# Rescheduling the cold-table transposes, their read-outs and the dense half of layer one across the prologue and the tile loop

A Trainium2 kernel in raw Bass, reviewed for correctness before it was run.

## The reference

~~~python
import numpy as np
import jax
import jax.numpy as jnp
def _softmax(x, axis=-1):
    return jax.nn.softmax(x, axis=axis)
def _gelu(x):
    return jax.nn.gelu(x, approximate=True)
def _silu(x):
    return jax.nn.silu(x)
def _sigmoid(x):
    return jax.nn.sigmoid(x)
def _layernorm(x, axis=-1, eps=1e-05):
    m = jnp.mean(x, axis=axis, keepdims=True)
    v = jnp.var(x, axis=axis, keepdims=True)
    return (x - m) / jnp.sqrt(v + eps)
def _scatter_add(tgt, idx, src, axis=0):
    return tgt.at[idx].add(src)
def _segment_sum(src, seg, n):
    return jax.ops.segment_sum(src, seg, n)
kernel_name = 'mk_dlrm_tower_d1_rec_r8_2349a2'
def setup_inputs(seed: int=0):
    np.random.seed(seed)
    _w = jnp.asarray
    def _rec_inputs():
        import jax
        import jax.numpy as jnp
        _tk = jax.random.key(seed)
        ids = jnp.stack([jax.random.randint(jax.random.fold_in(_tk, 200 + f), (512,), 0, v, jnp.int32) for f, v in enumerate([125000, 12500, 1250, 1250, 12500, 1000, 1000, 1000, 1250, 12500, 12500, 1250, 12500, 12500, 1250, 12500, 1000, 1250, 12500, 1000, 1250, 1250, 1250, 1250, 1000, 1250])], axis=1)
        tbl_0 = 0.05 * jax.random.normal(jax.random.fold_in(_tk, 500 + 0), (125000, 128), jnp.float32)
        tbl_1 = 0.05 * jax.random.normal(jax.random.fold_in(_tk, 500 + 1), (12500, 128), jnp.float32)
        tbl_2 = 0.05 * jax.random.normal(jax.random.fold_in(_tk, 500 + 2), (1250, 128), jnp.float32)
        tbl_3 = 0.05 * jax.random.normal(jax.random.fold_in(_tk, 500 + 3), (1250, 128), jnp.float32)
        tbl_4 = 0.05 * jax.random.normal(jax.random.fold_in(_tk, 500 + 4), (12500, 128), jnp.float32)
        tbl_5 = 0.05 * jax.random.normal(jax.random.fold_in(_tk, 500 + 5), (1000, 128), jnp.float32)
        tbl_6 = 0.05 * jax.random.normal(jax.random.fold_in(_tk, 500 + 6), (1000, 128), jnp.float32)
        tbl_7 = 0.05 * jax.random.normal(jax.random.fold_in(_tk, 500 + 7), (1000, 128), jnp.float32)
        tbl_8 = 0.05 * jax.random.normal(jax.random.fold_in(_tk, 500 + 8), (1250, 128), jnp.float32)
        tbl_9 = 0.05 * jax.random.normal(jax.random.fold_in(_tk, 500 + 9), (12500, 128), jnp.float32)
        tbl_10 = 0.05 * jax.random.normal(jax.random.fold_in(_tk, 500 + 10), (12500, 128), jnp.float32)
        tbl_11 = 0.05 * jax.random.normal(jax.random.fold_in(_tk, 500 + 11), (1250, 128), jnp.float32)
        tbl_12 = 0.05 * jax.random.normal(jax.random.fold_in(_tk, 500 + 12), (12500, 128), jnp.float32)
        tbl_13 = 0.05 * jax.random.normal(jax.random.fold_in(_tk, 500 + 13), (12500, 128), jnp.float32)
        tbl_14 = 0.05 * jax.random.normal(jax.random.fold_in(_tk, 500 + 14), (1250, 128), jnp.float32)
        tbl_15 = 0.05 * jax.random.normal(jax.random.fold_in(_tk, 500 + 15), (12500, 128), jnp.float32)
        tbl_16 = 0.05 * jax.random.normal(jax.random.fold_in(_tk, 500 + 16), (1000, 128), jnp.float32)
        tbl_17 = 0.05 * jax.random.normal(jax.random.fold_in(_tk, 500 + 17), (1250, 128), jnp.float32)
        tbl_18 = 0.05 * jax.random.normal(jax.random.fold_in(_tk, 500 + 18), (12500, 128), jnp.float32)
        tbl_19 = 0.05 * jax.random.normal(jax.random.fold_in(_tk, 500 + 19), (1000, 128), jnp.float32)
        tbl_20 = 0.05 * jax.random.normal(jax.random.fold_in(_tk, 500 + 20), (1250, 128), jnp.float32)
        tbl_21 = 0.05 * jax.random.normal(jax.random.fold_in(_tk, 500 + 21), (1250, 128), jnp.float32)
        tbl_22 = 0.05 * jax.random.normal(jax.random.fold_in(_tk, 500 + 22), (1250, 128), jnp.float32)
        tbl_23 = 0.05 * jax.random.normal(jax.random.fold_in(_tk, 500 + 23), (1250, 128), jnp.float32)
        tbl_24 = 0.05 * jax.random.normal(jax.random.fold_in(_tk, 500 + 24), (1000, 128), jnp.float32)
        tbl_25 = 0.05 * jax.random.normal(jax.random.fold_in(_tk, 500 + 25), (1250, 128), jnp.float32)
        _rk = jax.random.fold_in(_tk, 7)
        r_dense_features = -0.000520686 + 1.00062 * jax.random.normal(jax.random.fold_in(_rk, 101), (512, 128), jnp.float32)
        W_top1 = 0.0405887 * jax.random.normal(jax.random.fold_in(_tk, 801), (607, 512), jnp.float32)
        W_top2 = 0.0441942 * jax.random.normal(jax.random.fold_in(_tk, 802), (512, 256), jnp.float32)
        W_top3 = 0.0625 * jax.random.normal(jax.random.fold_in(_tk, 803), (256, 1), jnp.float32)
        b_top1 = jnp.zeros((512,), jnp.float32)
        b_top2 = jnp.zeros((256,), jnp.float32)
        return (r_dense_features, ids, tbl_0, tbl_1, tbl_2, tbl_3, tbl_4, tbl_5, tbl_6, tbl_7, tbl_8, tbl_9, tbl_10, tbl_11, tbl_12, tbl_13, tbl_14, tbl_15, tbl_16, tbl_17, tbl_18, tbl_19, tbl_20, tbl_21, tbl_22, tbl_23, tbl_24, tbl_25, W_top1, b_top1, W_top2, b_top2, W_top3)
    r_dense_features, ids, tbl_0, tbl_1, tbl_2, tbl_3, tbl_4, tbl_5, tbl_6, tbl_7, tbl_8, tbl_9, tbl_10, tbl_11, tbl_12, tbl_13, tbl_14, tbl_15, tbl_16, tbl_17, tbl_18, tbl_19, tbl_20, tbl_21, tbl_22, tbl_23, tbl_24, tbl_25, W_top1, b_top1, W_top2, b_top2, W_top3 = _rec_inputs()
    def _L0_rec_setup():
        import jax, jax.numpy as jnp
        import numpy as np
        B, F, D = (2048, 26, 128)
        key = jax.random.key(seed)
        k1, k2 = jax.random.split(key)
        dense_features = jax.random.normal(k1, (B, D), dtype=jnp.float32)
        sparse_values = jax.random.normal(k2, (B, F, D), dtype=jnp.float32)
        return {'dense_features': dense_features, 'sparse_values': sparse_values}
    _L0_rec_all = _L0_rec_setup()
    _L0_rec_in = {k: v for k, v in _L0_rec_all.items() if k in ()}
    del _L0_rec_all
    return {'r_dense_features': r_dense_features, 'ids': ids, 'tbl_0': tbl_0, 'tbl_1': tbl_1, 'tbl_2': tbl_2, 'tbl_3': tbl_3, 'tbl_4': tbl_4, 'tbl_5': tbl_5, 'tbl_6': tbl_6, 'tbl_7': tbl_7, 'tbl_8': tbl_8, 'tbl_9': tbl_9, 'tbl_10': tbl_10, 'tbl_11': tbl_11, 'tbl_12': tbl_12, 'tbl_13': tbl_13, 'tbl_14': tbl_14, 'tbl_15': tbl_15, 'tbl_16': tbl_16, 'tbl_17': tbl_17, 'tbl_18': tbl_18, 'tbl_19': tbl_19, 'tbl_20': tbl_20, 'tbl_21': tbl_21, 'tbl_22': tbl_22, 'tbl_23': tbl_23, 'tbl_24': tbl_24, 'tbl_25': tbl_25, 'W_top1': W_top1, 'b_top1': b_top1, 'W_top2': W_top2, 'b_top2': b_top2, 'W_top3': W_top3}
def reference(r_dense_features, ids, tbl_0, tbl_1, tbl_2, tbl_3, tbl_4, tbl_5, tbl_6, tbl_7, tbl_8, tbl_9, tbl_10, tbl_11, tbl_12, tbl_13, tbl_14, tbl_15, tbl_16, tbl_17, tbl_18, tbl_19, tbl_20, tbl_21, tbl_22, tbl_23, tbl_24, tbl_25, W_top1, b_top1, W_top2, b_top2, W_top3):
    import jax
    import jax.numpy as jnp
    def _L0_rec_ref(dense_features, sparse_values):
        import jax, jax.numpy as jnp
        import numpy as np
        B, F, D = (2048, 26, 128)
        sd = jnp.einsum('bfd,bd->bf', sparse_values, dense_features)
        ss = jnp.einsum('bfd,bgd->bfg', sparse_values, sparse_values)
        iu, ju = jnp.triu_indices(F, k=1)
        pairs = ss[:, iu, ju]
        return jnp.concatenate([dense_features, sd, pairs], axis=1)
    e = jnp.stack([tbl_0[ids[:, 0]], tbl_1[ids[:, 1]], tbl_2[ids[:, 2]], tbl_3[ids[:, 3]], tbl_4[ids[:, 4]], tbl_5[ids[:, 5]], tbl_6[ids[:, 6]], tbl_7[ids[:, 7]], tbl_8[ids[:, 8]], tbl_9[ids[:, 9]], tbl_10[ids[:, 10]], tbl_11[ids[:, 11]], tbl_12[ids[:, 12]], tbl_13[ids[:, 13]], tbl_14[ids[:, 14]], tbl_15[ids[:, 15]], tbl_16[ids[:, 16]], tbl_17[ids[:, 17]], tbl_18[ids[:, 18]], tbl_19[ids[:, 19]], tbl_20[ids[:, 20]], tbl_21[ids[:, 21]], tbl_22[ids[:, 22]], tbl_23[ids[:, 23]], tbl_24[ids[:, 24]], tbl_25[ids[:, 25]]], axis=1)
    z = _L0_rec_ref(r_dense_features, e)
    z = z.reshape(z.shape[0], -1)
    h = jnp.concatenate([z, r_dense_features], axis=1)
    h = jnp.maximum(h @ W_top1 + b_top1, 0.0)
    h = jnp.maximum(h @ W_top2 + b_top2, 0.0)
    y = h @ W_top3
    return y
_drawn_inputs = setup_inputs
def setup_inputs(seed=0):
    import zlib
    import numpy as np
    out = dict(_drawn_inputs(seed))
    spreads = {'b_top1': (0.0, 0.1), 'b_top2': (0.0, 0.1)}
    factors = {}
    for name, (base, spread) in spreads.items():
        noise = np.random.default_rng([zlib.crc32(name.encode()), seed]).standard_normal(out[name].shape)
        drawn = base * np.exp(spread * noise) if base else spread * noise
        out[name] = jnp.asarray(drawn.astype(out[name].dtype))
    for name, factor in factors.items():
        out[name] = (out[name] * factor).astype(out[name].dtype)
    return out
~~~

## The kernel before

This version passed the check below.

~~~python
from contextlib import ExitStack
import concourse.bass as bass
from concourse import mybir
F32 = mybir.dt.float32
F32R = mybir.dt.float32r
I32 = mybir.dt.int32
ALU = mybir.AluOpType
ACT = mybir.ActivationFunctionType
P = 128
BATCH, D, FIELDS = 512, 128, 26
H1, H2 = 512, 256
TILES = BATCH // P
SLOTS = FIELDS + 1
PITCH = 32
QUADS = P // PITCH
STEPS = -(-FIELDS // QUADS)
OC1, OC2 = H1 // P, H2 // P
HOT_ROWS = 1000
HOT = [5, 6, 7, 16, 19]
NHOT = len(HOT)
KT = 8
KP = HOT_ROWS // KT
KP_A = KP // 16 * 16
KS_ACT = [[4, 5, 6] if i % 2 == 0 else [4, 5] for i in range(NHOT)]
RUNS_DVE = [[(0, 2), (2, 4), (7, 8)] if i % 2 == 0 else [(0, 2), (2, 4), (6, 8)] for i in range(NHOT)]
RING = 3
EARLY = 1 + NHOT
SLOT_TABLES = HOT + [f for f in range(FIELDS) if f not in HOT]
COLD = SLOT_TABLES[NHOT:]
BATCHES, _slot = [], EARLY
while _slot < SLOTS:
    _end = min(SLOTS, 1 + QUADS * (-(-_slot // QUADS)))
    BATCHES.append((_slot, _end - _slot))
    _slot = _end
NB = len(BATCHES)
NB_DVE, NB_ACT = len(BATCHES[0::2]), len(BATCHES[1::2])
COLS = QUADS * FIELDS
PARTS = 4
BANKS = 2
PER_BANK = P // QUADS // PARTS // BANKS
BANK = 512
FOLD_DVE, FOLD_ACT = [0, 1], [2, 3]
def build(nc, ins, out):
    with ExitStack() as ctx:
        def sb(name, shape, dt=F32):
            return ctx.enter_context(nc.sbuf_tensor(name, shape, dt))
        def ps(name, shape):
            return ctx.enter_context(nc.psum_tensor(name, shape, F32))
        def sem(name):
            return ctx.enter_context(nc.semaphore(name))
        ids = sb("ids_sb", [P, TILES, FIELDS], I32)
        dense = sb("dense", [P, TILES, D])
        ident = sb("ident", [P, P])
        rows = sb("rows", [P, len(COLD), D])
        early = sb("early", [P, EARLY, BATCH])
        vecs = sb("vecs", [P, P, PITCH])
        dots = sb("dots", [P, STEPS, P])
        w1_dense = sb("w1_dense", [P, 2, H1])
        w1_fold = sb("w1_fold", [P, H1])
        w1_dots = sb("w1_dots", [P, STEPS, H1])
        w2 = sb("w2", [P, OC1, H2])
        w3 = sb("w3", [P, OC2])
        b1 = sb("b1", [P, OC1])
        b2 = sb("b2", [P, OC2])
        h1 = sb("h1", [P, OC1, P])
        h2 = sb("h2", [P, OC2, P])
        y = sb("y", [P, TILES])
        hot_ids = sb("hot_ids", [NHOT, BATCH], I32)
        hot_ids_r = sb("hot_ids_r", [NHOT, BATCH], F32R)
        ones_row = sb("ones_row", [NHOT, NHOT, P])
        ones_row_r = sb("ones_row_r", [NHOT, NHOT, P], F32R)
        table = sb("table", [P, NHOT, KT, D])
        table_hi = sb("table_hi", [P, NHOT, KT, D], F32R)
        table_lo = sb("table_lo", [P, NHOT, KT, D], F32R)
        row_id = sb("row_id", [P, KT])
        minus_row_id = sb("minus_row_id", [P, KT])
        distance = sb("distance", [P, 3, BATCH])
        one_hot = sb("one_hot", [P, RING, KT, BATCH], F32R)
        ps_dve = ps("ps_dve", [P, 4, P])
        ps_act = ps("ps_act", [P, 4, P])
        ps_gram = ps("ps_gram", [P, 2 * BANKS, BANK])
        ps_h_bank = ps("ps_h_bank", [P, 2, BANK])
        ps_h_dve = ps_h_bank[:, 0, 0:H1 // 2].rearrange("h (o p) -> h o p", p=P)
        ps_h_act = ps_h_bank[:, 1, 0:H1 // 2].rearrange("h (o p) -> h o p", p=P)
        ps_h2_dve, ps_h2_act = ps_gram[:, 0, 0:P], ps_gram[:, 1, 0:P]
        ps_y = ps_gram[:, 2, 0:1]
        ps_pick = ps_gram[:, 0:2, :]
        ps_ids = ps_gram[:, 2:4, :]
        s_ids = sem("s_ids")
        s_dense = sem("s_dense")
        s_hot_ids = sem("s_hot_ids")
        s_table = [sem(f"s_table{i}") for i in range(NHOT)]
        s_w1 = sem("s_w1")
        s_w2 = sem("s_w2")
        s_zero = sem("s_zero")
        s_ident = sem("s_ident")
        s_row_id = sem("s_row_id")
        s_minus = sem("s_minus")
        s_pad = sem("s_pad")
        s_w1_fold = sem("s_w1_fold")
        s_ones = sem("s_ones")
        s_ones_row = sem("s_ones_row")
        s_ones_row_r = sem("s_ones_row_r")
        s_hot_ids_r = sem("s_hot_ids_r")
        s_ps_ids = sem("s_ps_ids")
        s_distance = sem("s_distance")
        s_hi = sem("s_hi")
        s_lo = sem("s_lo")
        s_hot_dve = sem("s_hot_dve")
        s_hot_act = sem("s_hot_act")
        s_picked = sem("s_picked")
        s_pick_read = sem("s_pick_read")
        s_rows = [sem(f"s_rows{g}") for g in range(NB)]
        s_dense_tp = sem("s_dense_tp")
        s_tp = sem("s_tp")
        s_dve_read = sem("s_dve_read")
        s_act_read = sem("s_act_read")
        s_early = sem("s_early")
        s_gram = sem("s_gram")
        s_fold_dve = sem("s_fold_dve")
        s_fold_act = sem("s_fold_act")
        s_h1_dve = sem("s_h1_dve")
        s_h1_act = sem("s_h1_act")
        s_h2 = sem("s_h2")
        s_y = sem("s_y")
        s_h_dve_read = sem("s_h_dve_read")
        s_h_act_read = sem("s_h_act_read")
        s_h2_dve_read = sem("s_h2_dve_read")
        s_h2_act_read = sem("s_h2_act_read")
        s_y_read = sem("s_y_read")
        s_out = sem("s_out")
        DENSE_READ = 1
        def wait_reuse(eng, s, count):
            if not (isinstance(count, int) and count <= 0):
                eng.wait_ge(s, count)
        def steps_made(steps, i, n=0):
            return sum(len(x) for x in steps[:i]) + n
        def slots_block(g):
            s0, n = BATCHES[g]
            return vecs[:, :, s0:s0 + n].rearrange("d p f -> d f p")
        def fold_blocks(samples, part):
            src = ps_gram[:, part % 2 * BANKS:(part % 2 + 1) * BANKS, 0:PER_BANK * COLS].rearrange(
                "a k (g s c) -> a k g s c", g=PER_BANK, s=QUADS)
            dst = dots[:, :, :].rearrange("a j (h k g s) -> a h s k g j", h=PARTS, k=BANKS, g=PER_BANK)
            for s in samples:
                for q in range(QUADS):
                    steps = len(range(q, FIELDS, QUADS))
                    yield (dst[PITCH * q:PITCH * (q + 1), part, s, :, :, 0:steps],
                           src[PITCH * s:PITCH * (s + 1), :, :, s, q:FIELDS:QUADS])
        block = ctx.enter_context(nc.Block())
        @block.sync
        def _(sp):
            def load_table(i):
                whole = ins[f"tbl_{HOT[i]}"].rearrange("(p k) d -> p k d", k=KT)
                sp.dma_start(table[0:KP_A, i], whole[0:KP_A]).then_inc(s_table[i], 16)
                sp.dma_start(table[KP_A:KP, i], whole[KP_A:KP]).then_inc(s_table[i], 16)
            sp.dma_start(ids[:, :, :], ins["ids"].rearrange("(p t) f -> p t f", t=TILES)).then_inc(s_ids, 16)
            sp.dma_start(hot_ids[:, :], ins["hot_ids"]).then_inc(s_hot_ids, 16)
            load_table(0)
            sp.dma_start(dense[:, :, :], ins["r_dense_features"].rearrange("(p t) d -> p t d", t=TILES)
                         ).then_inc(s_dense, 16)
            load_table(1)
            for i in range(2, NHOT):
                sp.wait_ge(s_hi, i - 1)
                load_table(i)
            sp.wait_ge(s_hi, NHOT - 1)
            sp.dma_start(w1_dense[:, :, :], ins["w1_dense"]).then_inc(s_w1, 16)
            sp.dma_start(w1_dots[:, :, :], ins["w1_dots"]).then_inc(s_w1, 16)
            sp.dma_start(b1[:, :], ins["b_top1"]).then_inc(s_w1, 16)
            sp.dma_start(w2[:, :, :], ins["W_top2"]).then_inc(s_w2, 16)
            sp.dma_start(b2[:, :], ins["b_top2"]).then_inc(s_w2, 16)
            sp.dma_start(w3[:, :], ins["W_top3"]).then_inc(s_w2, 16)
            sp.wait_ge(s_y_read, TILES)
            sp.dma_start(out.rearrange("(p t) o -> p (t o)", t=TILES), y[:, :]).then_inc(s_out, 16)
            sp.wait_ge(s_out, 16)
        @block.gpsimd
        def _(pool):
            nc.gpsimd.memset(ones_row[:, :, :], 1.0).then_inc(s_ones, 1)
            pool.wait_ge(s_ones, 1)
            nc.gpsimd.affine_select(out=ones_row[:, :, :], in_=ones_row[:, :, :], compare_op=ALU.is_equal, fill=0.0,
                                    base=0, pattern=[[-1, NHOT], [0, P]], channel_multiplier=1
                                    ).then_inc(s_ones_row, 1)
            nc.gpsimd.memset(ident[:, :], 0.0).then_inc(s_zero, 1)
            nc.gpsimd.iota(row_id[:, :], [[1, KT]], base=0, channel_multiplier=KT,
                           allow_small_or_imprecise_dtypes=True).then_inc(s_row_id, 1)
            pool.wait_ge(s_zero, 1)
            nc.gpsimd.affine_select(out=ident[:, :], in_=ident[:, :], compare_op=ALU.not_equal, fill=1.0,
                                    base=0, pattern=[[-1, P]], channel_multiplier=1).then_inc(s_ident, 1)
            pool.wait_ge(s_ids, 16)
            for t in range(TILES):
                for g, (s0, n) in enumerate(BATCHES):
                    if t >= 1:
                        pool.wait_ge(s_tp, (t - 1) * NB + g + 1)
                    for slot in range(s0, s0 + n):
                        f = SLOT_TABLES[slot - 1]
                        pool.indirect_dma_start(
                            out=rows[:, slot - EARLY, :], out_offset=None, in_=ins[f"tbl_{f}"],
                            in_offset=bass.IndirectOffsetOnAxis(ap=ids[:, t, f:f + 1], axis=0),
                        ).then_inc(s_rows[g], 16)
        @block.tensor
        def _(pe):
            def spread_ids(i):
                for bank in (ps_ids, ps_h_bank):
                    last = pe.matmul(bank[:, i % 2, :], ones_row_r[:, i, :], hot_ids_r[:, :],
                                     start=True, stop=True)
                last.then_inc(s_ps_ids, 1)
            def pick(i):
                pe.wait_ge(s_hi, i + 1)
                if i >= 2:
                    pe.wait_ge(s_pick_read, i - 1)
                for k in range(KT):
                    if k in KS_ACT[i]:
                        pe.wait_ge(s_hot_act, steps_made(KS_ACT, i, KS_ACT[i].index(k) + 1))
                    for n, (k0, _) in enumerate(RUNS_DVE[i]):
                        if k == k0:
                            pe.wait_ge(s_hot_dve, steps_made(RUNS_DVE, i, n + 1))
                    if k == 0:
                        pe.wait_ge(s_lo, i + 1)
                    for part in (table_hi, table_lo):
                        last = pe.matmul(ps_pick[:, i % 2, :], part[0:KP, i, k, :], one_hot[0:KP, i % RING, k, :],
                                         start=(part is table_hi and k == 0), stop=(part is table_lo and k == KT - 1))
                last.then_inc(s_picked, 1)
            def transposes(t, g):
                s0, n = BATCHES[g]
                pe.wait_ge(s_rows[g], t * (16 * n) + 16 * n)
                if g % 2 == 0:
                    bank = ps_dve
                    pe.wait_ge(s_dve_read, t * NB_DVE + (DENSE_READ + g // 2))
                else:
                    bank = ps_act
                    wait_reuse(pe, s_act_read, t * NB_ACT + g // 2)
                for k in range(n):
                    last = pe.transpose(bank[:, k, :], rows[:, s0 - EARLY + k, :], ident[:, :])
                last.then_inc(s_tp, 1)
            def dense_part(t):
                for bank, o0, s_read in ((ps_h_act, OC1 // 2, s_h_act_read), (ps_h_dve, 0, s_h_dve_read)):
                    wait_reuse(pe, s_read, t * (OC1 // 2))
                    for o in range(OC1 // 2):
                        pe.matmul(bank[:, o, :], w1_fold[:, (o0 + o) * P:(o0 + o + 1) * P],
                                  early[:, 0, bass.ds(t * P, P)], start=(o == 0), stop=False,
                                  skip_group_check=True)
            def pe_tile(t, following=True):
                def next_transposes(*batches):
                    for g in batches if following else ():
                        transposes(t + 1, g)
                pe.wait_ge(s_early, t + 1)
                pe.wait_ge(s_dve_read, t * NB_DVE + (DENSE_READ + NB_DVE))
                pe.wait_ge(s_act_read, t * NB_ACT + NB_ACT)
                wait_reuse(pe, s_y_read, t)
                for part in range(PARTS):
                    if part >= 2:
                        pe.wait_ge(s_fold_dve, t * PARTS + (part - 1))
                        pe.wait_ge(s_fold_act, t * PARTS + (part - 1))
                    for g in range(BANKS * PER_BANK):
                        p0 = QUADS * (part * BANKS * PER_BANK + g)
                        c0 = g % PER_BANK * COLS
                        last = pe.matmul(ps_gram[:, part % 2 * BANKS + g // PER_BANK, c0:c0 + COLS],
                                         vecs[:, p0:p0 + QUADS, :], vecs[:, p0:p0 + QUADS, 1:SLOTS],
                                         start=True, stop=True)
                    last.then_inc(s_gram, 1)
                next_transposes(0)
                pe.wait_ge(s_fold_dve, t * PARTS + PARTS)
                pe.wait_ge(s_fold_act, t * PARTS + PARTS)
                for bank, o0, s_done in ((ps_h_act, OC1 // 2, s_h1_act), (ps_h_dve, 0, s_h1_dve)):
                    for o in range(OC1 // 2):
                        for j in range(STEPS):
                            k = PITCH * min(QUADS, FIELDS - QUADS * j)
                            last = pe.matmul(bank[:, o, :], w1_dots[0:k, j, (o0 + o) * P:(o0 + o + 1) * P],
                                             dots[0:k, j, :], start=False, stop=(j == STEPS - 1),
                                             skip_group_check=True)
                    last.then_inc(s_done, 1)
                next_transposes(1, 2)
                for c in (2, 3, 0, 1):
                    pe.wait_ge(s_h_act_read if c >= 2 else s_h_dve_read, t * 2 + (c % 2 + 1))
                    for bank, o in ((ps_h2_act, 1), (ps_h2_dve, 0)):
                        last = pe.matmul(bank, w2[:, c, o * P:(o + 1) * P], h1[:, c, :],
                                         start=(c == 2), stop=(c == 1))
                        if c == 1:
                            last.then_inc(s_h2, 1)
                next_transposes(3)
                pe.wait_ge(s_h2_dve_read, t + 1)
                pe.wait_ge(s_h2_act_read, t + 1)
                for c in range(OC2):
                    last = pe.matmul(ps_y, h2[:, c, :], w3[:, c:c + 1], start=(c == 0), stop=(c == OC2 - 1))
                last.then_inc(s_y, 1)
                if following:
                    transposes(t + 1, 4)
                    dense_part(t + 1)
                next_transposes(*range(5, NB))
            pe.wait_ge(s_ones_row_r, 1)
            pe.wait_ge(s_hot_ids_r, 1)
            spread_ids(0)
            spread_ids(1)
            pe.wait_ge(s_ident, 1)
            for i in range(NHOT):
                pick(i)
                if i + 2 < NHOT:
                    spread_ids(i + 2)
                if i == 0:
                    pe.wait_ge(s_dense, 16)
                    for t in range(TILES):
                        last = pe.transpose(ps_dve[:, t, :], dense[:, t, :], ident[:, :])
                    last.then_inc(s_dense_tp, 1)
                if i < NB:
                    transposes(0, i)
            for g in range(NHOT, NB):
                transposes(0, g)
            pe.wait_ge(s_pad, 1)
            pe.wait_ge(s_w1, 48)
            pe.wait_ge(s_w2, 48)
            pe.wait_ge(s_w1_fold, 1)
            dense_part(0)
            pe_tile(0)
            with pe.Fori(1, TILES - 1) as t:
                pe_tile(t)
            pe_tile(TILES - 1, following=False)
        @block.vector
        def _(dve):
            dve.wait_ge(s_ones_row, 1)
            nc.vector.tensor_copy(ones_row_r[:, :, :], ones_row[:, :, :]).then_inc(s_ones_row_r, 1)
            nc.vector.memset(vecs[:, :, SLOTS:PITCH], 0.0).then_inc(s_pad, 1)
            dve.wait_ge(s_row_id, 1)
            def one_hots(i):
                dve.wait_ge(s_ps_ids, i + 1)
                if i >= RING:
                    dve.wait_ge(s_picked, i - RING + 1)
                for n, (k0, k1) in enumerate(RUNS_DVE[i]):
                    shape = [KP, k1 - k0, BATCH]
                    nc.vector.tensor_tensor(
                        one_hot[0:KP, i % RING, k0:k1, :],
                        ps_ids[0:KP, i % 2, :].unsqueeze(1).to_broadcast(shape),
                        row_id[0:KP, k0:k1].unsqueeze(2).to_broadcast(shape), ALU.is_equal).then_inc(s_hot_dve, 1)
                    if n == 0:
                        dve.wait_ge(s_hi, i + 1)
                        nc.vector.tensor_sub(table_lo[0:KP, i], table[0:KP, i],
                                             table_hi[0:KP, i].bitcast(F32)).then_inc(s_lo, 1)
            def read_transposed(t, g):
                dve.wait_ge(s_tp, t * NB + (g + 1))
                nc.vector.tensor_copy(slots_block(g), ps_dve[:, 0:BATCHES[g][1], :]).then_inc(s_dve_read, 1)
            one_hots(0)
            one_hots(1)
            dve.wait_ge(s_dense_tp, 1)
            nc.vector.tensor_copy(early[:, 0, :], ps_dve[:, :, :].rearrange("d t p -> d (t p)")
                                  ).then_inc(s_dve_read, 1)
            for i in range(2, NHOT):
                one_hots(i)
                if i % 2 == 0:
                    read_transposed(0, i - 2)
            dve.wait_ge(s_w1, 48)
            nc.vector.tensor_add(w1_fold[:, :], w1_dense[:, 0, :], w1_dense[:, 1, :]).then_inc(s_w1_fold, 1)
            dve.wait_ge(s_w2, 48)
            for g in range((NHOT - 1) // 2 * 2, NB, 2):
                read_transposed(0, g)
            def dve_tile(t, following=True):
                def read_next(*batches):
                    for g in batches if following else ():
                        if g % 2 == 0:
                            read_transposed(t + 1, g)
                for part in range(PARTS):
                    dve.wait_ge(s_gram, t * PARTS + (part + 1))
                    for dst, src in fold_blocks(FOLD_DVE, part):
                        last = nc.vector.tensor_copy(dst, src)
                    last.then_inc(s_fold_dve, 1)
                read_next(0)
                dve.wait_ge(s_h1_dve, t + 1)
                for o in range(OC1 // 2):
                    nc.vector.tensor_scalar(h1[:, o, :], ps_h_dve[:, o, :], b1[:, o:o + 1], 0.0,
                                            ALU.add, ALU.max).then_inc(s_h_dve_read, 1)
                read_next(1, 2)
                dve.wait_ge(s_h2, t * OC2 + OC2)
                nc.vector.tensor_scalar(h2[:, 0, :], ps_h2_dve, b2[:, 0:1], 0.0,
                                        ALU.add, ALU.max).then_inc(s_h2_dve_read, 1)
                read_next(3)
                dve.wait_ge(s_y, t + 1)
                nc.vector.tensor_copy(y[:, bass.ds(t, 1)], ps_y).then_inc(s_y_read, 1)
                read_next(*range(4, NB))
            dve_tile(0)
            with dve.Fori(1, TILES - 1) as t:
                dve_tile(t)
            dve_tile(TILES - 1, following=False)
        @block.scalar
        def _(act):
            act.wait_ge(s_hot_ids, 16)
            nc.scalar.copy(hot_ids_r[:, :], hot_ids[:, :]).then_inc(s_hot_ids_r, 1)
            act.wait_ge(s_row_id, 1)
            nc.scalar.mul(minus_row_id[:, :], row_id[:, :], -1.0).then_inc(s_minus, 1)
            def read_picked(i):
                act.wait_ge(s_picked, i + 1)
                nc.scalar.copy(early[:, 1 + i, :], ps_pick[:, i % 2, :]).then_inc(s_pick_read, 1)
            def read_transposed(t, g):
                act.wait_ge(s_tp, t * NB + (g + 1))
                nc.scalar.copy(slots_block(g), ps_act[:, 0:BATCHES[g][1], :]).then_inc(s_act_read, 1)
            def place_early(t):
                act.wait_ge(s_gram, t * PARTS)
                nc.scalar.copy(vecs[:, :, 0:EARLY].rearrange("d p f -> d f p"),
                               early[:, :, bass.ds(t * P, P)]).then_inc(s_early, 1)
            def round_table(i):
                act.wait_ge(s_table[i], 32)
                nc.scalar.copy(table_hi[0:KP, i], table[0:KP, i]).then_inc(s_hi, 1)
            round_table(0)
            act.wait_ge(s_minus, 1)
            for i in range(NHOT):
                if i >= 1:
                    act.wait_ge(s_hot_act, steps_made(KS_ACT, i))
                act.wait_ge(s_ps_ids, i + 1)
                for n, k in enumerate(KS_ACT[i]):
                    nc.scalar.activation(distance[0:KP, n, :], ps_h_bank[0:KP, i % 2, :], ACT.Abs,
                                         bias=minus_row_id[0:KP, k:k + 1]).then_inc(s_distance, 1)
                if i >= RING:
                    act.wait_ge(s_picked, i - RING + 1)
                for n, k in enumerate(KS_ACT[i]):
                    act.wait_ge(s_distance, steps_made(KS_ACT, i, n + 1))
                    nc.scalar.activation(one_hot[0:KP, i % RING, k, :], distance[0:KP, n, :], ACT.Relu,
                                         bias=1.0, scale=-1.0).then_inc(s_hot_act, 1)
                if i + 1 < NHOT:
                    round_table(i + 1)
                if i >= 1:
                    read_picked(i - 1)
                if i >= 2 and i % 2 == 1:
                    read_transposed(0, i - 2)
            act.wait_ge(s_dve_read, DENSE_READ)
            act.wait_ge(s_pick_read, NHOT - 1)
            nc.scalar.copy(vecs[:, :, 0:NHOT].rearrange("d p f -> d f p"), early[:, 0:NHOT, 0:P])
            act.wait_ge(s_picked, NHOT)
            nc.scalar.copy(vecs[:, :, NHOT:EARLY].rearrange("d p f -> d (f p)"),
                           ps_pick[:, (NHOT - 1) % 2, 0:P]).then_inc(s_early, 1)
            read_picked(NHOT - 1)
            for g in range(NHOT // 2 * 2 - 1, NB, 2):
                read_transposed(0, g)
            act.wait_ge(s_pick_read, NHOT)
            act.wait_ge(s_w1, 48)
            act.wait_ge(s_w2, 48)
            def act_tile(t, following=True):
                def read_next(*batches):
                    for g in batches if following else ():
                        if g % 2 == 1:
                            read_transposed(t + 1, g)
                for part in range(PARTS):
                    act.wait_ge(s_gram, t * PARTS + (part + 1))
                    for dst, src in fold_blocks(FOLD_ACT, part):
                        last = nc.scalar.copy(dst, src)
                    last.then_inc(s_fold_act, 1)
                if following:
                    place_early(t + 1)
                act.wait_ge(s_h1_act, t + 1)
                for o in range(OC1 // 2, OC1):
                    nc.scalar.activation(h1[:, o, :], ps_h_act[:, o - OC1 // 2, :], ACT.Relu,
                                         bias=b1[:, o:o + 1]).then_inc(s_h_act_read, 1)
                read_next(1, 2)
                act.wait_ge(s_h2, t * OC2 + 1)
                nc.scalar.activation(h2[:, 1, :], ps_h2_act, ACT.Relu,
                                     bias=b2[:, 1:2]).then_inc(s_h2_act_read, 1)
                read_next(3, *range(4, NB))
            act_tile(0)
            with act.Fori(1, TILES - 1) as t:
                act_tile(t)
            act_tile(TILES - 1, following=False)
def lay_out(inputs):
    import numpy as np
    arrays = {n: np.ascontiguousarray(inputs[n])
              for n in ["r_dense_features", "ids"] + [f"tbl_{f}" for f in range(FIELDS)]}
    arrays["hot_ids"] = np.ascontiguousarray(
        arrays["ids"][:, HOT].reshape(P, TILES, NHOT).transpose(2, 1, 0).reshape(NHOT, BATCH))
    w1 = np.asarray(inputs["W_top1"])
    pairs = w1[D:D + SLOTS * (SLOTS - 1) // 2]
    row_of = {pair: r for r, pair in enumerate((a, b) for a in range(SLOTS) for b in range(a + 1, SLOTS))}
    vector = [0] + [1 + f for f in SLOT_TABLES]
    arrays["w1_dense"] = np.ascontiguousarray(np.stack([w1[:D], w1[-D:]], axis=1))
    w1_dots = np.zeros((P, STEPS, H1), w1.dtype)
    for b in range(1, SLOTS):
        j, q = divmod(b - 1, QUADS)
        for a in range(b):
            w1_dots[PITCH * q + a, j] = pairs[row_of[min(vector[a], vector[b]), max(vector[a], vector[b])]]
    arrays["w1_dots"] = w1_dots
    arrays["b_top1"] = np.ascontiguousarray(np.asarray(inputs["b_top1"]).reshape(OC1, P).T)
    arrays["b_top2"] = np.ascontiguousarray(np.asarray(inputs["b_top2"]).reshape(OC2, P).T)
    arrays["W_top2"] = np.ascontiguousarray(np.asarray(inputs["W_top2"]).reshape(OC1, P, H2).transpose(1, 0, 2))
    arrays["W_top3"] = np.ascontiguousarray(np.asarray(inputs["W_top3"]).reshape(OC2, P).T)
    return arrays
def kernel(**inputs):
    import concourse.bacc as bacc
    from concourse.bass_utils import run_bass_kernel_spmd
    nc = bacc.Bacc("TRN2", target_bir_lowering=False, num_devices=1)
    arrays = lay_out(inputs)
    ins = {n: nc.dram_tensor(f"in_{n}", a.shape, mybir.dt.from_np(a.dtype), kind="ExternalInput").ap()
           for n, a in arrays.items()}
    out = nc.dram_tensor("out_y", (BATCH, 1), F32, kind="ExternalOutput").ap()
    build(nc, ins, out)
    r = run_bass_kernel_spmd(nc, [{f"in_{n}": a for n, a in arrays.items()}], core_ids=[0])
    return r.results[0]["out_y"]
~~~

## The change

The change spreads the transposes of the gathered rows more evenly. In the prologue they run in pairs, one for VectorE and one for ScalarE, after picks 1, 2 and 3, so that all six batches of tile 0 are placed before the hot-table lookup ends. In the tile loop two batches go after the Gram products, two after layer two and two after the output product. `dense_part` is split by bank: the ScalarE half now fills TensorE's time while the Gram blocks are folded, and the VectorE half is still issued one tile ahead.

~~~diff
--- before.py
+++ after.py
@@ -33,8 +33,9 @@
     BATCHES.append((_slot, _end - _slot))
     _slot = _end
 NB = len(BATCHES)
 NB_DVE, NB_ACT = len(BATCHES[0::2]), len(BATCHES[1::2])
+assert NB == 2 * (NHOT - 2)
 COLS = QUADS * FIELDS
 PARTS = 4
 BANKS = 2
 PER_BANK = P // QUADS // PARTS // BANKS
@@ -231,15 +232,14 @@
                     wait_reuse(pe, s_act_read, t * NB_ACT + g // 2)
                 for k in range(n):
                     last = pe.transpose(bank[:, k, :], rows[:, s0 - EARLY + k, :], ident[:, :])
                 last.then_inc(s_tp, 1)
-            def dense_part(t):
-                for bank, o0, s_read in ((ps_h_act, OC1 // 2, s_h_act_read), (ps_h_dve, 0, s_h_dve_read)):
-                    wait_reuse(pe, s_read, t * (OC1 // 2))
-                    for o in range(OC1 // 2):
-                        pe.matmul(bank[:, o, :], w1_fold[:, (o0 + o) * P:(o0 + o + 1) * P],
-                                  early[:, 0, bass.ds(t * P, P)], start=(o == 0), stop=False,
-                                  skip_group_check=True)
+            def dense_part(t, bank, o0, s_read):
+                wait_reuse(pe, s_read, t * (OC1 // 2))
+                for o in range(OC1 // 2):
+                    pe.matmul(bank[:, o, :], w1_fold[:, (o0 + o) * P:(o0 + o + 1) * P],
+                              early[:, 0, bass.ds(t * P, P)], start=(o == 0), stop=False,
+                              skip_group_check=True)
             def pe_tile(t, following=True):
                 def next_transposes(*batches):
                     for g in batches if following else ():
                         transposes(t + 1, g)
@@ -257,9 +257,10 @@
                         last = pe.matmul(ps_gram[:, part % 2 * BANKS + g // PER_BANK, c0:c0 + COLS],
                                          vecs[:, p0:p0 + QUADS, :], vecs[:, p0:p0 + QUADS, 1:SLOTS],
                                          start=True, stop=True)
                     last.then_inc(s_gram, 1)
-                next_transposes(0)
+                dense_part(t, ps_h_act, OC1 // 2, s_h_act_read)
+                next_transposes(0, 1)
                 pe.wait_ge(s_fold_dve, t * PARTS + PARTS)
                 pe.wait_ge(s_fold_act, t * PARTS + PARTS)
                 for bank, o0, s_done in ((ps_h_act, OC1 // 2, s_h1_act), (ps_h_dve, 0, s_h1_dve)):
                     for o in range(OC1 // 2):
@@ -268,26 +269,24 @@
                             last = pe.matmul(bank[:, o, :], w1_dots[0:k, j, (o0 + o) * P:(o0 + o + 1) * P],
                                              dots[0:k, j, :], start=False, stop=(j == STEPS - 1),
                                              skip_group_check=True)
                     last.then_inc(s_done, 1)
-                next_transposes(1, 2)
                 for c in (2, 3, 0, 1):
                     pe.wait_ge(s_h_act_read if c >= 2 else s_h_dve_read, t * 2 + (c % 2 + 1))
                     for bank, o in ((ps_h2_act, 1), (ps_h2_dve, 0)):
                         last = pe.matmul(bank, w2[:, c, o * P:(o + 1) * P], h1[:, c, :],
                                          start=(c == 2), stop=(c == 1))
                         if c == 1:
                             last.then_inc(s_h2, 1)
-                next_transposes(3)
+                next_transposes(2, 3)
                 pe.wait_ge(s_h2_dve_read, t + 1)
                 pe.wait_ge(s_h2_act_read, t + 1)
                 for c in range(OC2):
                     last = pe.matmul(ps_y, h2[:, c, :], w3[:, c:c + 1], start=(c == 0), stop=(c == OC2 - 1))
                 last.then_inc(s_y, 1)
+                next_transposes(*range(4, NB))
                 if following:
-                    transposes(t + 1, 4)
-                    dense_part(t + 1)
-                next_transposes(*range(5, NB))
+                    dense_part(t + 1, ps_h_dve, 0, s_h_dve_read)
             pe.wait_ge(s_ones_row_r, 1)
             pe.wait_ge(s_hot_ids_r, 1)
             spread_ids(0)
             spread_ids(1)
@@ -300,17 +299,16 @@
                     pe.wait_ge(s_dense, 16)
                     for t in range(TILES):
                         last = pe.transpose(ps_dve[:, t, :], dense[:, t, :], ident[:, :])
                     last.then_inc(s_dense_tp, 1)
-                if i < NB:
-                    transposes(0, i)
-            for g in range(NHOT, NB):
-                transposes(0, g)
+                elif i < NHOT - 1:
+                    transposes(0, 2 * i - 2)
+                    transposes(0, 2 * i - 1)
             pe.wait_ge(s_pad, 1)
             pe.wait_ge(s_w1, 48)
             pe.wait_ge(s_w2, 48)
             pe.wait_ge(s_w1_fold, 1)
-            dense_part(0)
+            dense_part(0, ps_h_dve, 0, s_h_dve_read)
             pe_tile(0)
             with pe.Fori(1, TILES - 1) as t:
                 pe_tile(t)
             pe_tile(TILES - 1, following=False)
@@ -333,8 +331,10 @@
                     if n == 0:
                         dve.wait_ge(s_hi, i + 1)
                         nc.vector.tensor_sub(table_lo[0:KP, i], table[0:KP, i],
                                              table_hi[0:KP, i].bitcast(F32)).then_inc(s_lo, 1)
+                        if i >= 3:
+                            read_transposed(0, 2 * (i - 3))
             def read_transposed(t, g):
                 dve.wait_ge(s_tp, t * NB + (g + 1))
                 nc.vector.tensor_copy(slots_block(g), ps_dve[:, 0:BATCHES[g][1], :]).then_inc(s_dve_read, 1)
             one_hots(0)
@@ -343,15 +343,12 @@
             nc.vector.tensor_copy(early[:, 0, :], ps_dve[:, :, :].rearrange("d t p -> d (t p)")
                                   ).then_inc(s_dve_read, 1)
             for i in range(2, NHOT):
                 one_hots(i)
-                if i % 2 == 0:
-                    read_transposed(0, i - 2)
+            read_transposed(0, NB - 2)
             dve.wait_ge(s_w1, 48)
             nc.vector.tensor_add(w1_fold[:, :], w1_dense[:, 0, :], w1_dense[:, 1, :]).then_inc(s_w1_fold, 1)
             dve.wait_ge(s_w2, 48)
-            for g in range((NHOT - 1) // 2 * 2, NB, 2):
-                read_transposed(0, g)
             def dve_tile(t, following=True):
                 def read_next(*batches):
                     for g in batches if following else ():
                         if g % 2 == 0:
@@ -365,13 +362,12 @@
                 dve.wait_ge(s_h1_dve, t + 1)
                 for o in range(OC1 // 2):
                     nc.vector.tensor_scalar(h1[:, o, :], ps_h_dve[:, o, :], b1[:, o:o + 1], 0.0,
                                             ALU.add, ALU.max).then_inc(s_h_dve_read, 1)
-                read_next(1, 2)
                 dve.wait_ge(s_h2, t * OC2 + OC2)
                 nc.vector.tensor_scalar(h2[:, 0, :], ps_h2_dve, b2[:, 0:1], 0.0,
                                         ALU.add, ALU.max).then_inc(s_h2_dve_read, 1)
-                read_next(3)
+                read_next(2)
                 dve.wait_ge(s_y, t + 1)
                 nc.vector.tensor_copy(y[:, bass.ds(t, 1)], ps_y).then_inc(s_y_read, 1)
                 read_next(*range(4, NB))
             dve_tile(0)
@@ -415,19 +411,17 @@
                 if i + 1 < NHOT:
                     round_table(i + 1)
                 if i >= 1:
                     read_picked(i - 1)
-                if i >= 2 and i % 2 == 1:
-                    read_transposed(0, i - 2)
+                if i >= 2:
+                    read_transposed(0, 2 * i - 3)
             act.wait_ge(s_dve_read, DENSE_READ)
             act.wait_ge(s_pick_read, NHOT - 1)
             nc.scalar.copy(vecs[:, :, 0:NHOT].rearrange("d p f -> d f p"), early[:, 0:NHOT, 0:P])
             act.wait_ge(s_picked, NHOT)
             nc.scalar.copy(vecs[:, :, NHOT:EARLY].rearrange("d p f -> d (f p)"),
                            ps_pick[:, (NHOT - 1) % 2, 0:P]).then_inc(s_early, 1)
             read_picked(NHOT - 1)
-            for g in range(NHOT // 2 * 2 - 1, NB, 2):
-                read_transposed(0, g)
             act.wait_ge(s_pick_read, NHOT)
             act.wait_ge(s_w1, 48)
             act.wait_ge(s_w2, 48)
             def act_tile(t, following=True):
@@ -439,15 +433,15 @@
                     act.wait_ge(s_gram, t * PARTS + (part + 1))
                     for dst, src in fold_blocks(FOLD_ACT, part):
                         last = nc.scalar.copy(dst, src)
                     last.then_inc(s_fold_act, 1)
+                read_next(1)
                 if following:
                     place_early(t + 1)
                 act.wait_ge(s_h1_act, t + 1)
                 for o in range(OC1 // 2, OC1):
                     nc.scalar.activation(h1[:, o, :], ps_h_act[:, o - OC1 // 2, :], ACT.Relu,
                                          bias=b1[:, o:o + 1]).then_inc(s_h_act_read, 1)
-                read_next(1, 2)
                 act.wait_ge(s_h2, t * OC2 + 1)
                 nc.scalar.activation(h2[:, 1, :], ps_h2_act, ACT.Relu,
                                      bias=b2[:, 1:2]).then_inc(s_h2_act_read, 1)
                 read_next(3, *range(4, NB))
~~~

## The check

The check is the build for the chip, then a run in the instruction-level simulator with its race detector on. The run must end, and the outputs must be finite and agree with the reference within bounds. The ways it can end:

A. it passes
B. a data race: two accesses to the same memory (SBUF, PSUM or DRAM) that nothing orders, a PSUM bank conflict among them
C. a semaphore race: a wait that different increments can meet, or an increment or clear that is not ordered with a wait and can change what the wait sees
D. deadlock or hang: instructions wait on each other for ever, whether the build finds the cycle, the simulator stops, or the run times out
E. NaN or inf turns up in an output or on the way
F. wrong values: finite, but they differ from the reference by more than the check allows
G. a read of memory that was never written or still holds another tile's data, or an access out of bounds
H. the build refuses the kernel: no space, an operand or instruction that the hardware rules do not allow, or a check of the builder such as low-precision accumulation
I. the chip stops the program with an error

## The review, before the run

The constants come first. `BATCHES` is (6,3), (9,4), (13,4), (17,4), (21,4), (25,2), so NB = 6 and `assert NB == 2 * (NHOT - 2)` holds. `NB_DVE` and `NB_ACT` are both 3.

**Prologue, deadlock.** TensorE transposes batches 0,1 after pick 1, batches 2,3 after pick 2 and batches 4,5 after pick 3.
- Batch 2 needs `s_dve_read` >= 2. VectorE's read of batch 0 sits in `one_hots(3)` and needs only `s_ps_ids` 4, `s_picked` 1, `s_hi` 4 and `s_tp` 1, all reachable.
- Batch 3 needs `s_act_read` >= 1, from ScalarE at i = 2.
- Batch 4 needs `s_dve_read` >= 3, from `one_hots(4)`, which needs `s_tp` 3. Batch 5 needs `s_act_read` >= 2, from ScalarE at i = 3.
- Pick 4 needs `s_pick_read` >= 3, also from i = 3. No cycle is found.

**Tile loop.** VectorE reads 0, 2, 4 and ScalarE reads 1, 3, 5, three each per tile, as the waits count.
- ScalarE's `read_next(1)` follows all four `s_gram` waits, so `vecs` is free. Batch 1 is transposed before TensorE waits on the folds.
- Batches 2,3 need reads 0,1, and batches 4,5 need reads 2,3. All of these come earlier in their engines' streams.
- Gathers into `rows` still wait for `s_tp` of the same batch one tile back.

**`ps_h` banks.** `dense_part(t, ps_h_act, ...)` waits for `s_h_act_read` >= 2t. The VectorE half at the end of tile t waits for 2(t+1). Each bank gets one `start` per tile, on o = 0, before its `w1_dots` products. In the prologue, the last `distance` reads of both banks are covered by pick 3 and pick 4 waiting on `s_hot_act`. Safe.

**`ps_gram` banks 2,3 in tile 0.** The one-hot reads of `ps_ids` are covered by the `s_hot_dve` waits in `pick`. Safe.

**`ps_gram` bank 0 in tile 0: least trust.** `ps_pick` is `ps_gram[:, 0:2, :]`, so pick 4 leaves its result in bank 0. ScalarE reads it twice.
- The first read is the copy of `ps_pick[:, (NHOT - 1) % 2, 0:P]` into `vecs`, which carries `.then_inc(s_early, 1)`.
- The second is `read_picked(NHOT - 1)`, which reads all 512 columns into `early[:, 5, :]` and increments `s_pick_read` to 5.

TensorE's next write to bank 0 is part 0 of the Gram in `pe_tile(0)`, groups 0 to 3, columns 0 to 415. Before it, TensorE waits for `s_early` >= 1, `s_dve_read` >= 4, `s_act_read` >= 3 and the pad, weight and fold semaphores. It never waits for `s_pick_read` >= 5; its highest such wait is 3, in pick 4. `act.wait_ge(s_pick_read, NHOT)` binds only ScalarE.

Before the change, the loop `for g in range(NHOT // 2 * 2 - 1, NB, 2)` put ScalarE's reads of batches 3 and 5 after `read_picked(4)`. So `s_act_read` >= 3 also meant that the last pick had been read. Now batch 5 is read inside the loop at i = 4 and `s_act_read` reaches 3 before `read_picked(4)` is issued. `s_early` also fires one instruction before it.

VectorE's semaphores and the weight DMAs do not depend on that read. Nothing therefore orders a ScalarE read of bank 0 against a TensorE write to the same bank, partitions and columns. The Trainium skill's PSUM page says that such accesses collide in hardware and must be guarded by semaphore. Late weight DMAs may keep the two apart in time, but that is not an ordering.

Bank 1 is safe: `read_picked(3)` precedes ScalarE's batch-5 read.

**Other points.** Shapes, layouts and numerics do not change. `read_transposed` is defined before `one_hots` is first called. No new operand form appears. If the unordered read lost its data, `early[:, 5, :]` would be wrong for tiles 1 to 3, but the race detector should stop first.

Chances: A 9%, B 83%, C 2%, D 2%, E 0.5%, F 2%, G 1%, H 0.3%, I 0.2%.

Forecast: B

## The result

The version failed with a data race.

~~~text
PsumBankConflict: PSUM bank conflict (core 0): PE WRITE(ps_gram) and the earlier Activation READ(ps_gram) both use PSUM bank 2, partitions 0-31, and nothing orders them: the earlier instruction is Activation instruction #43 and engine PE is only synchronized with Activation instructions through #42. Two engines may not access one 2048-byte PSUM bank within the same 32-partition quadrant at the same time, reads included and whether or not their bytes overlap (here partitions 0-127 on Activation and 0-127 on PE): the bank is one single-ported RAM per partition and the hardware does not arbitrate. On trn2 the NEFF runs to completion and NRT reports TRAINIUM_NC_ERROR_TYPE_PSUM_COLLISION (NRT_EXEC_COMPLETED_WITH_ERR, code 1004), a colliding read can return corrupted data and a colliding Activation or DVE write is mostly dropped; measured for every pairing of a PE write, an Activation read or write and a DVE read or write in one block, clean across quadrants and across banks. Order the two with a semaphore wait, or put them on different banks. (neuron-cc's scheduler fences such pairs, in a pass concourse does not run; Tile serializes the accesses to each PSUM bank.)
Prior Instruction I-1249 : ACT TensorCopy wait:S[s_picked]>=5 out=[dt.float32@early_set+2560:[[3072, 128], [1, 512]]] in=[dt.float32@ps_gram_set:[[2048, 128], [1, 512]]]  update:S[s_pick_read]++1
Current Instruction I-542 :  PE Matmult wait:S[s_act_read]>=3 out=[dt.float32@ps_gram_set:[[2048, 128], [1, 104]]] in=[dt.float32@vecs_set+1:[[4096, 128], [32, 4], [1, 26]], dt.float32@vecs_set:[[4096, 128], [1, 128]]] start_tensor_calc=True stop_tensor_calc=True tile_size=(128, 128) tile_position=(0, 0) 
~~~

## The repair

A later version passed the same check. Against the failing version:

~~~diff
--- before.py
+++ after.py
@@ -85,8 +85,8 @@
         ps_h_act = ps_h_bank[:, 1, 0:H1 // 2].rearrange("h (o p) -> h o p", p=P)
         ps_h2_dve, ps_h2_act = ps_gram[:, 0, 0:P], ps_gram[:, 1, 0:P]
         ps_y = ps_gram[:, 2, 0:1]
-        ps_pick = ps_gram[:, 0:2, :]
-        ps_ids = ps_gram[:, 2:4, :]
+        ps_pick = ps_gram[:, 2:4, :]
+        ps_ids = ps_gram[:, 0:2, :]
         s_ids = sem("s_ids")
         s_dense = sem("s_dense")
         s_hot_ids = sem("s_hot_ids")
@@ -248,6 +248,8 @@
                 pe.wait_ge(s_act_read, t * NB_ACT + NB_ACT)
                 wait_reuse(pe, s_y_read, t)
                 for part in range(PARTS):
+                    if part == 1:
+                        pe.wait_ge(s_pick_read, NHOT)
                     if part >= 2:
                         pe.wait_ge(s_fold_dve, t * PARTS + (part - 1))
                         pe.wait_ge(s_fold_act, t * PARTS + (part - 1))
~~~

## Which parts matter

Each of these was run through the same check:

- only the part of the repair at lines 88 to 89 (from `ps_pick = ps_gram[:, 0:2, :]`) of the failing version: failed with a data race, as before
- only the part of the repair at lines 251 to 251 (from `if part >= 2:`) of the failing version: failed with a data race, as before

## Why

In the failing version, the race is over the first bank of `ps_gram`, which `ps_pick = ps_gram[:, 0:2, :]` shares with the Gram products.

`pick(4)` writes `ps_pick[:, 0, :]`, because 4 % 2 = 0. ScalarE reads that bank twice at the end of its prologue. The first read copies 128 columns into `vecs` and carries `.then_inc(s_early, 1)`. The second is `read_picked(NHOT - 1)`, which reads all 512 columns into `early[:, 5, :]` and increments `s_pick_read`.

The message fits the second read. Its output offset 2560 is 5 × 512, its wait is `S[s_picked]>=5`, and its update is `S[s_pick_read]++1`. The TensorE instruction writes `ps_gram` from offset 0 over 104 columns, which is group 0 of part 0 in `pe_tile(0)`. The tool's "PSUM bank 2" is a physical number: `ps_dve` and `ps_act` take one bank each ahead of `ps_gram` if banks are handed out in order.

Counting ScalarE's prologue from 1, stand-alone waits left out, gives:
- two set-up instructions and `round_table(0)`: #1 to #3;
- the five trips, with 7, 6, 9, 7 and 8 instructions: #4 to #40;
- the copy of `early[:, 0:NHOT, 0:P]`: #41;
- the copy that raises `s_early`: #42;
- `read_picked(NHOT - 1)`: #43.

So "through #42" is what the wait for `s_early` >= 1 gives TensorE. The wait `S[s_act_read]>=3` adds nothing, because the read of batch 5 is #40, the last instruction of the i = 4 trip. TensorE's highest wait on `s_pick_read` is 3, in `pick(4)`. The line `act.wait_ge(s_pick_read, NHOT)` holds back only ScalarE.

The change removed an implied order. Before it, `for g in range(NHOT // 2 * 2 - 1, NB, 2):` read batches 3 and 5 after `read_picked(NHOT - 1)`. TensorE's wait for the third `s_act_read` increment therefore also covered the read of the last pick. Moving those reads into the loop as `read_transposed(0, 2 * i - 3)` lets the count reach 3 earlier. The wait kept its number and lost that meaning.

The repair has two parts, and the runs show that neither is enough alone.
- **The wait alone.** `pe.wait_ge(s_pick_read, NHOT)` stands before part 1, but with `ps_pick` in banks 0 and 1 the conflicting write is in part 0, ahead of the wait.
- **The swap alone.** It moves the last pick to `ps_gram` index 2. Part 0 writes indices 0 and 1 and becomes safe, but part 1 writes indices 2 and 3, and the only waits between the parts begin at `part >= 2`.

Together they are a cure. Part 1, the first Gram part to write the bank, now waits on the increment that the reading instruction itself makes. `ps_ids`, moved under part 0, is covered by `pick` waiting on every `s_hot_dve` run. In later tiles the wait is already met, since `s_pick_read` stays at 5.

The swap is a matter of placement: it lets part 0 run while ScalarE finishes. A single wait for `s_pick_read` >= 5 before part 0, with no swap, should also order the pair; not run.

The split of `dense_part` and the new transpose order in the tile loop have no part in this message, and both stay in the repaired version. The two partial runs are reported only as data races, so which pair each one named is inferred from the code.

## On a chip

It can do harm on a chip. The Trainium skill's PSUM page reports that a TensorE write meeting a ScalarE read in one bank and quadrant raises a collision error at the end of the run and mostly gives the reader wrong data, which here would spoil `early[:, 5, :]`, used for tiles 1 to 3. Whether the two overlap in time depends on when the weight DMAs, the fold of the dense weights and the batch reads finish; no chip run is shown.

## The review in hindsight

The review was right in both the letter and the place. The step that decided it was asking what TensorE's waits before the first Gram write prove about ScalarE's last read of bank 0. It found that "`s_act_read` reaches 3 before `read_picked(4)` is issued" and that "`s_early` also fires one instruction before it". The tool's "through #42" against "#43" is that one-instruction gap.

It also compared with the old order, where the removed loop had put the batch 3 and 5 reads behind the last pick, and so explained why an unchanged wait stopped being enough. Its clearing of bank 1, because `read_picked(3)` precedes the batch 5 read, agrees with the code.

## What to carry to other kernels

When instructions on one engine are reordered, list every wait on another engine that counts their semaphore, and ask which earlier reads that count used to imply. A wait whose number does not change can lose an order it once carried. If a PSUM bank is used again under another name, check, for each engine that used the bank under the old name, that some wait of the new writer covers that engine's last access. A wait placed partway through a stage orders only the accesses issued after it, which fits the failure of the wait alone here.
